# A change to a kernel

A Trainium2 kernel in raw Bass. Each change is traced through the code before it is run; then its result is given, and at the end why.

## The inputs

From the reference program:

~~~python
kernel_name = 'mk_conv_preact_d1_conv_nhwc64_5c4015'
_drawn_inputs = setup_inputs
def setup_inputs(seed: int = 0):
    np.random.seed(seed)
    _w = jnp.asarray
    def _rec_inputs():
        import jax
        import jax.numpy as jnp
        _gk = jax.random.key(seed)
        x = -0.0004039 + 1 * jax.random.normal(jax.random.fold_in(_gk, 1), (1, 512, 384, 64), jnp.float32)
        return x
    x = _rec_inputs()
    def _L0_conv_setup():
        import jax, jax.numpy as jnp
        import numpy as np
        INF = 1000000000.0
        EPS = 1e-05
        def layer_norm(x, g, b):
            mu = jnp.mean(x, axis=-1, keepdims=True)
            var = jnp.mean(jnp.square(x - mu), axis=-1, keepdims=True)
            return (x - mu) * jax.lax.rsqrt(var + EPS) * g + b
        key = jax.random.key(seed)
        ks = jax.random.split(key, 12)
        B, S, N = (1, 512, 384)
        c_in, c_hid, c_z, H = (64, 32, 128, 8)
        d = c_hid * H
        sc = lambda fan: 1.0 / np.sqrt(fan)
        return {'m': jax.random.normal(ks[0], (B, S, N, c_in), jnp.float32), 'z': jax.random.normal(ks[1], (B, N, N, c_z), jnp.float32), 'mask': jnp.ones((B, N, N), jnp.float32), 'gamma_m': jnp.ones((c_in,), jnp.float32), 'beta_m': jnp.zeros((c_in,), jnp.float32), 'gamma_z': jnp.ones((c_z,), jnp.float32), 'beta_z': jnp.zeros((c_z,), jnp.float32), 'w_z': jax.random.normal(ks[2], (c_z, H), jnp.float32) * sc(c_z), 'b_z': jnp.zeros((H,), jnp.float32), 'w_v': jax.random.normal(ks[3], (c_in, d), jnp.float32) * sc(c_in), 'b_v': jnp.zeros((d,), jnp.float32), 'w_g': jax.random.normal(ks[4], (c_in, d), jnp.float32) * sc(c_in), 'b_g': jnp.zeros((d,), jnp.float32), 'w_o': jax.random.normal(ks[5], (d, c_in), jnp.float32) * sc(d), 'b_o': jnp.zeros((c_in,), jnp.float32)}
    _L0_conv_all = _L0_conv_setup()
    _L0_conv_in = {k: v for k, v in _L0_conv_all.items() if k in ('z', 'mask', 'gamma_m', 'beta_m', 'gamma_z', 'beta_z', 'w_z', 'b_z', 'w_v', 'b_v', 'w_g', 'b_g', 'w_o', 'b_o', )}
    del _L0_conv_all
    return {
        "x": x,
        "L0_conv_z": _L0_conv_in["z"],
        "L0_conv_mask": _L0_conv_in["mask"],
        "L0_conv_gamma_m": _L0_conv_in["gamma_m"],
        "L0_conv_beta_m": _L0_conv_in["beta_m"],
        "L0_conv_gamma_z": _L0_conv_in["gamma_z"],
        "L0_conv_beta_z": _L0_conv_in["beta_z"],
        "L0_conv_w_z": _L0_conv_in["w_z"],
        "L0_conv_b_z": _L0_conv_in["b_z"],
        "L0_conv_w_v": _L0_conv_in["w_v"],
        "L0_conv_b_v": _L0_conv_in["b_v"],
        "L0_conv_w_g": _L0_conv_in["w_g"],
        "L0_conv_b_g": _L0_conv_in["b_g"],
        "L0_conv_w_o": _L0_conv_in["w_o"],
        "L0_conv_b_o": _L0_conv_in["b_o"],
    }
def setup_inputs(seed=0):
    import zlib
    import numpy as np
    out = dict(_drawn_inputs(seed))
    spreads = {'L0_conv_gamma_m': (1.0, 0.6),
     'L0_conv_beta_m': (0.0, 0.1),
     'L0_conv_gamma_z': (1.0, 0.6),
     'L0_conv_beta_z': (0.0, 2.0),
     'L0_conv_b_z': (0.0, 2.0),
     'L0_conv_b_v': (0.0, 0.1),
     'L0_conv_b_g': (0.0, 2.0),
     'L0_conv_b_o': (0.0, 0.1)}
    factors = {}
    for name, (base, spread) in spreads.items():
        noise = np.random.default_rng([zlib.crc32(name.encode()), seed]).standard_normal(out[name].shape)
        drawn = base * np.exp(spread * noise) if base else spread * noise
        out[name] = jnp.asarray(drawn.astype(out[name].dtype))
    for name, factor in factors.items():
        out[name] = (out[name] * factor).astype(out[name].dtype)
    return out
~~~

## The kernel

This version passes the check below. Parts that the changes do not touch are left out, as marked.

~~~python
from contextlib import ExitStack
import concourse.bass as bass
from concourse import mybir
F32 = mybir.dt.float32
F16 = mybir.dt.float16
I32 = mybir.dt.int32
ALU = mybir.AluOpType
ACT = mybir.ActivationFunctionType
AX_X = mybir.AxisListType.X
ABSMAX = bass.bass_isa.ReduceOp.absmax
P = 128
EPS = 1e-5
INF = 1e9
W_SCALE = 2.0 ** 14
W_TARGET = 2.0 ** 7
R = 8
# ... lines 17 to 23 stand in the diff
    H = w_z.shape[-1]
    D = w_v.shape[-1]
    HC = D // H
# ... lines 27 to 43 stand in the diff
    z_flat = z.rearrange("o (p t) k c -> p (o t k) c", t=T)
    mask_rows = mask.rearrange("o (p t) k -> p (o t) k", t=T)
    with ExitStack() as ctx:
        def sb(name, shape, dt):
            return ctx.enter_context(nc.sbuf_tensor(name, shape, dt))
        def sem(name):
            return ctx.enter_context(nc.semaphore(name))
        xa = sb("xa", [P, 2, R * T, C], F32)
        xs = sb("xs", [P, 2, R, T, 2 * C], F16)
        reg_a = sb("reg_a", [P, 4608], F32)
        reg_v = sb("reg_v", [P, 12288], F32)
        reg_g = sb("reg_g", [P, 9216], F32)
        reg_o = sb("reg_o", [P, 3072], F32)
        wth = sb("wth", [P, T, H, N], F16)
        reg_w = sb("reg_w", [P, 4608], F32)
        wtl = reg_w[:, :].bitcast(F16).rearrange("p (t h q) -> p t h q", t=T, h=H)
        xt = reg_a[:, 0:3072].bitcast(F16).rearrange("p (b q n) -> p b q n", b=2, q=PAIRS)
        sq = reg_a[:, 3072:4608].rearrange("p (r c) -> p r c", c=C)
        vh = reg_v[:, 0:6144].bitcast(F16).rearrange("p (b t h s c) -> p b t h s c", b=2, t=T, h=H, s=R)
        vl = reg_v[:, 6144:12288].bitcast(F16).rearrange("p (b t h s c) -> p b t h s c", b=2, t=T, h=H, s=R)
        gate = reg_g[:, 0:4096].rearrange("p (b s n) -> p b s n", b=2, s=R)
        gated = reg_g[:, 4096:8192].rearrange("p (b s n) -> p b s n", b=2, s=R)
        gth = reg_g[:, 8192:8704].bitcast(F16).rearrange("p (b n) -> p b n", b=2)
        gtl = reg_g[:, 8704:9216].bitcast(F16).rearrange("p (b n) -> p b n", b=2)
# ... lines 68 to 77 stand in the diff
        bvg = reg_w[0:1, 1024:1536]
        wfull = reg_w[:, 1536:2048]
        centre_m = reg_w[:, 2048:2176]
# ... lines 81 to 88 left out
        zb = sb("zb", [P, 3, ZB, CZ], F32)
        lraw = sb("lraw", [P, 512], F32)
        mk = sb("mk", [P, N], F32)
        tmp = zb[:, 0, :, :].rearrange("p a b -> p (a b)")[:, 0:GRP * NX * 2].rearrange("p (g x) -> p g x", g=GRP)
        gn = zb[:, 1, :, :].rearrange("p a b -> p (a b)")[:, 0:6 * GRP].rearrange("p (a g) -> p a g", a=6)
        ident = sb("ident", [P, P], F32)
# ... lines 95 to 103 left out
        bzo = sb("bzo", [P, H + C], F32)
# ... lines 105 to 114 left out
        ln_sum = sb("ln_sum", [P, R * T], F32)
        ln_mean = sb("ln_mean", [P, R * T], F32)
        ln_ssq = sb("ln_ssq", [P, R * T], F32)
        ln_var = sb("ln_var", [P, R * T], F32)
        ln_rstd = sb("ln_rstd", [P, R * T], F32)
        nmax = sb("nmax", [P, H], F32)
        esum = sb("esum", [P, H], F32)
        einv = sb("einv", [P, H], F32)
        bank = [ctx.enter_context(nc.psum_tensor(f"bank{i}", [P, 512], F32)) for i in range(8)]
        ps_o = bank[0:2]
        ps_xt = bank[2][:, 0:128].bitcast(F16)
        ps_gt, ps_v, ps_g, ps_p = bank[3], bank[4], bank[5], bank[6]
        ps_lg, ps_back, ps_w = bank[4], bank[5], bank[6:8]
# ... lines 128 to 134 stand in the diff
        consts = sem("consts")
        dlink = sem("dlink")
        prep_w = sem("prep_w")
# ... lines 138 to 141 left out
        zt_pe = sem("zt_pe")
# ... lines 143 to 146 left out
        bk_sb = sem("bk_sb")
        zst_done = sem("zst_done")
        xst_done = sem("xst_done")
        zvar_ready = sem("zvar_ready")
        zstd_ready = sem("zstd_ready")
        soft_in = sem("soft_in")
        soft_exp = sem("soft_exp")
        soft_w = sem("soft_w")
        wt_pe = sem("wt_pe")
        wh_sb = sem("wh_sb")
        wl_sb = sem("wl_sb")
# ... lines 158 to 161 left out
        gn_ready = sem("gn_ready")
        ln_shifted = sem("ln_shifted")
        ln_scaled = sem("ln_scaled")
        ln_summed = sem("ln_summed")
        ln_mean_ok = sem("ln_mean_ok")
        ln_centred = sem("ln_centred")
        ln_squared = sem("ln_squared")
        ln_ssummed = sem("ln_ssummed")
        ln_var_ok = sem("ln_var_ok")
        ln_rstd_ok = sem("ln_rstd_ok")
        ln_normed = sem("ln_normed")
        xhi_done = sem("xhi_done")
# ... lines 174 to 185 left out
        gt_pe = sem("gt_pe")
        gth_sb = sem("gth_sb")
        gtl_sb = sem("gtl_sb")
# ... lines 189 to 199 stand in the diff
            with eng.Fori(0, LOOPS) as it:
                for c in range(FIRST, FIRST + PERIOD):
                    step(it, c)
            for c in range(FIRST, FIRST + STEPS + 5 - TAIL):
                step(LOOPS, c)
        def exists(it, c, shift):
            return not isinstance(it, int) or 0 <= PERIOD * it + c + shift < STEPS
        def wait(eng, s, it, per, n):
            if isinstance(it, int):
# ... lines 209 to 215 stand in the diff
            sp.dma_start(wvg[:, 0:D], w_v).then_inc(par_load, 16)
            sp.dma_start(wvg[:, D:2 * D], w_g).then_inc(par_load, 16)
            sp.dma_start(bvg[:, 0:D], b_v.rearrange("(a n) -> a n", a=1)).then_inc(par_load, 16)
            sp.dma_start(bvg[:, D:2 * D], b_g.rearrange("(a n) -> a n", a=1)).then_inc(par_load, 16)
            sp.dma_start(wo[:, :, :], w_o.rearrange("(a p) n -> p a n", a=2)).then_inc(par_load, 16)
            sp.dma_start(wz[:, :], w_z).then_inc(par_load, 16)
            sp.dma_start(vec[:, 0:1], gamma_z.rearrange("(p a) -> p a", a=1)).then_inc(par_load, 16)
            sp.dma_start(vec[:, 1:2], beta_z.rearrange("(p a) -> p a", a=1)).then_inc(par_load, 16)
            sp.dma_start(vec[0:C, 2:3], gamma_m.rearrange("(p a) -> p a", a=1)).then_inc(par_load, 16)
            sp.dma_start(vec[0:C, 3:4], beta_m.rearrange("(p a) -> p a", a=1)).then_inc(par_load, 16)
            sp.dma_start(brow[:, 0:H], b_z.rearrange("(a n) -> a n", a=1)).then_inc(par_load, 16)
            sp.dma_start(brow[:, H:H + C], b_o.rearrange("(a n) -> a n", a=1)).then_inc(par_load, 16)
            def at(n, size):
# ... lines 229 to 257 stand in the diff
            def load_res(row, slot):
                sp.dma_start(ob[:, slot, :, :, :].rearrange("p s t c -> p s (t c)"),
# ... lines 260 to 266 stand in the diff
                sp.wait_ge(xhi_done, m - 1)
                sp.wait_ge(xlo_done, m - 1)
                load_x(m * R, m % 2)
            def serve(it, e, more_x, more_res):
                row, row_x, row_res = (at(it * 2 + (e + d), R) for d in (0, 4, 2))
                normed, ended, stored = at(it * 2 + (e + 3), 1), at(it * 2 + (e + 1), T), at(it + 1, 16)
                if more_x:
                    sp.wait_ge(xhi_done, normed)
                    sp.wait_ge(xlo_done, normed)
                    load_x(row_x, e)
                sp.wait_ge(fin_sb, ended)
                sp.dma_start(out_rows[:, bass.ds(row, R), :],
                             ob[:, e, :, :, :].rearrange("p s t c -> p s (t c)")).then_inc(out_store[e], 16)
                sp.wait_ge(out_store[e], stored)
# ... lines 281 to 289 left out
        def _(pool):
            pool.memset(ident[:, :], 0.0).then_inc(consts, 1)
# ... lines 292 to 309 left out
            pool.memset(eps_c[:, :], EPS).then_inc(consts, 1)
            pool.memset(mhalf[:, :], -0.5).then_inc(consts, 1)
            for b in range(2):
                pool.memset(xs[:, b, :, :, C - 1:C], 1.0).then_inc(xs_const, 1)
                pool.memset(xs[:, b, :, :, 2 * C - 1:2 * C], 0.0).then_inc(xs_const, 1)
            pool.wait_ge(wmax_ready, 1)
# ... lines 316 to 322 stand in the diff
            rstd_b = gn_rstd[:, :].unsqueeze(1).broadcast_to([P, R * T, C])
            bo_b = bzo[:, H:H + C].unsqueeze(1).broadcast_to([P, R * T, C])
            lnm_b = ln_mean[:, :].unsqueeze(2).broadcast_to([P, R * T, C])
            lnr_b = ln_rstd[:, :].unsqueeze(2).broadcast_to([P, R * T, C])
            def normalise(it, e):
                a = xa[:, e, :, :]
                wait(pool, xa_load[e], it, 16, 16)
                pool.tensor_tensor(a, a, mean_b, op=ALU.subtract).then_inc(ln_shifted, 1)
                wait(pool, ln_shifted, it, 2, e + 1)
                pool.tensor_tensor(a, a, rstd_b, op=ALU.mult).then_inc(ln_scaled, 1)
                wait(pool, ln_mean_ok, it, 2, e + 1)
                pool.tensor_tensor(a, a, lnm_b, op=ALU.subtract).then_inc(ln_centred, 1)
                wait(pool, ln_var_ok, it, 2, e + 1)
                pool.tensor_tensor(ln_rstd[:, :], ln_var[:, :], mhalf[:, :], op=ALU.pow).then_inc(ln_rstd_ok, 1)
                wait(pool, ln_rstd_ok, it, 2, e + 1)
                pool.tensor_tensor(a, a, lnr_b, op=ALU.mult).then_inc(ln_normed, 1)
                wait(pool, xhi_done, it, 2, e + 1)
                lo = xs[:, e, :, :, C:2 * C - 1].rearrange("p s t c -> p (s t) c")
                hi = xs[:, e, :, :, 0:C - 1].rearrange("p s t c -> p (s t) c")
                pool.tensor_tensor(lo, a[:, :, 0:C - 1], hi, op=ALU.subtract).then_inc(xlo_done, 1)
            def residual(it, e):
                r = ob[:, e, :, :, :].rearrange("p s t c -> p (s t) c")
                wait(pool, res_load[e], it, 16, 16)
                pool.tensor_tensor(r, r, bo_b, op=ALU.add).then_inc(res_ready, 1)
            normalise(0, 0)
            with pool.Fori(0, NG // 2 - 1) as it:
# ... lines 349 to 351 left out
                residual(it, 1)
            normalise(NG // 2 - 1, 1)
            residual(NG // 2 - 1, 0)
# ... lines 355 to 363 stand in the diff
                            wait(act, lg_pe, i, ITER, n - 1)
                            for j in range(4):
                                wait(act, zt_pe, i, 4 * ITER, 4 * n + j + 1)
                                act.activation(ztr[:, b % 2, j, :], bank[j][:, :], ACT.Copy).then_inc(zt_sb, 1)
                        if b:
# ... lines 369 to 390 stand in the diff
                    q = c - 4
                    wait(act, gt_pe, it, PERIOD, q + 1)
                    wait(act, p_pe, it, PERIOD, q - 1)
                    act.activation(gth[:, q % 2, :], ps_gt[:, :], ACT.Copy).then_inc(gth_sb, 1)
                if exists(it, c, 12):
                    q = c + 12
                    t, sp_ = q % PAIRS // 4, q % 4
                    wait(act, v_pe, it, PERIOD, q + 1)
                    if q % PAIRS == 0:
                        wait(act, o_pe, it, PERIOD, q - PAIRS)
# ... lines 401 to 403 left out
                if exists(it, c, 4):
                    q = c + 4
                    wait(act, g_pe, it, PERIOD, q + 1)
                    if q % 4 == 0:
                        wait(act, gated_sb, it, PERIOD, q - 4)
                    act.activation(gate[:, q // 4 % 2, 2 * (q % 4):2 * (q % 4) + 2, :]
                                   .rearrange("p s n -> p (s n)"), ps_g[:, :], ACT.Sigmoid,
                                   scale=wback[:, 1:2]).then_inc(g_sb, 1)
# ... lines 412 to 424 stand in the diff
            links = [0]
            def link(ins):
                ins.then_inc(dlink, 1)
                links[0] += 1
                dve.wait_ge(dlink, links[0])
            dve.wait_ge(par_load, 12 * 16)
            dve.wait_ge(consts, 16)
            dve.tensor_copy(ident16[:, :], ident[:, :])
            dve.tensor_tensor(centre_m[:, :], ident[:, :], mean_m[:, :], op=ALU.subtract)
# ... lines 434 to 453 left out
            dve.tensor_scalar(wback[:, :], wpow[:, :], 1.0 / W_TARGET, None, ALU.mult)
            link(dve.tensor_scalar(wscale[:, :], wscale[:, :], W_TARGET, None, ALU.mult))
            dve.tensor_tensor(oscale[:, :], wback[:, 0:1], wback[:, 2:3], op=ALU.mult)
            for i in range(2):
                dve.tensor_scalar(wvg_hi[:, i * D:(i + 1) * D], wfull[:, i * D:(i + 1) * D], wscale[:, i:i + 1],
                                  None, ALU.mult)
            link(dve.tensor_scalar(wo_hi[:, :, :], wo[:, :, :], wscale[:, 2:3], None, ALU.mult))
            for i in range(2):
                dve.scalar_tensor_tensor(wvg_lo[:, i * D:(i + 1) * D], wfull[:, i * D:(i + 1) * D],
# ... lines 463 to 471 stand in the diff
                        dve.tensor_copy(
                            lg[:, t, :, bass.ds(i * (ITER * ZB) + b * ZB, ZB)]
                            .rearrange("p h (j k) -> p h j k", k=4),
# ... lines 475 to 529 stand in the diff
            link(dve.tensor_scalar(gn[:, 0, :], gn[:, 0, :], 1.0 / cnt, None, ALU.mult))
            nop = dve.tensor_copy(gn[:, 1, :], gn[:, 0, :])
            nop.then_inc(gn_part, 1)
            link(dve.tensor_tensor(tmp, xst3[:, :, :, 1], gn[:, 0, :].unsqueeze(2).broadcast_to([P, GRP, cnt]),
                                   op=ALU.subtract))
            link(dve.tensor_tensor(tmp, tmp, tmp, op=ALU.mult))
            link(dve.tensor_reduce(gn[:, 2, :], tmp, axis=AX_X, op=ALU.add))
            link(dve.tensor_reduce(gn[:, 3, :], xst3[:, :, :, 2], axis=AX_X, op=ALU.add))
            link(dve.scalar_tensor_tensor(gn[:, 2, :], gn[:, 2, :], float(XB), gn[:, 3, :], ALU.mult, ALU.add))
            dve.wait_ge(gn_mm, 1)
            for e in range(2):
                dve.tensor_copy(gn_mean[:, :].rearrange("p (g e) -> p g e", e=2)[:, :, e], ps_w[1][:, 0:GRP])
            link(dve.tensor_tensor(gn[:, 3, :], gn[:, 0, :], ps_w[1][:, 0:GRP], op=ALU.subtract))
            link(dve.tensor_tensor(gn[:, 3, :], gn[:, 3, :], gn[:, 3, :], op=ALU.mult))
            dve.scalar_tensor_tensor(gn[:, 2, :], gn[:, 2, :], 1.0 / (cnt * XB), gn[:, 3, :],
                                     ALU.mult, ALU.add).then_inc(gn_part, 1)
            dve.wait_ge(gn_mm, 2)
            dve.tensor_scalar(gn[:, 4, :], ps_w[1][:, GRP:2 * GRP], EPS, None, ALU.add).then_inc(gn_var, 1)
            dve.wait_ge(gn_std, 1)
            link(dve.reciprocal(gn[:, 3, :], gn[:, 5, :]))
# ... lines 550 to 555 stand in the diff
                    q = c + 13
                    wait(dve, xt_pe, it, PERIOD, q + 1)
                    if q % PAIRS == 0:
                        wait(dve, g_pe, it, PERIOD, q - PAIRS)
                    dve.tensor_copy(xt[:, two(q), q % PAIRS, :], ps_xt).then_inc(xt_sb, 1)
                if exists(it, c, -4):
                    q = c - 4
                    wait(dve, gth_sb, it, PERIOD, q + 1)
                    dve.tensor_tensor(gtl[:, q % 2, :], ps_gt[:, :], gth[:, q % 2, :], op=ALU.subtract)\
                       .then_inc(gtl_sb, 1)
                if exists(it, c, 0):
                    q, f, hp = c, c // 4, c % 4
                    wait(dve, o_pe, it, PERIOD, q + 1)
                    if hp == 0:
                        wait(dve, g_sb, it, PERIOD, q + 4)
                        wait(dve, gt_pe, it, PERIOD, q - 4)
                    heads = slice(2 * hp * (D // H), (2 * hp + 2) * (D // H))
                    dve.scalar_tensor_tensor(gated[:, f % 2, :, heads],
                                             ps_o[q % 2][:, :].rearrange("p (s n) -> p s n", s=R), 1.0 / W_SCALE,
                                             gate[:, f % 2, :, heads], ALU.mult, ALU.mult).then_inc(gated_sb, 1)
                if exists(it, c, 12):
                    q = c + 12
                    t, sp_ = q % PAIRS // 4, q % 4
                    wait(dve, vh_sb, it, PERIOD, q + 1)
                    view = lambda v: v[:, two(q), t, :, 2 * sp_:2 * sp_ + 2, :].rearrange("p h s c -> p s h c")
                    dve.tensor_tensor(view(vl), ps_v[:, :].rearrange("p (s h c) -> p s h c", s=2, h=H), view(vh),
                                      op=ALU.subtract).then_inc(vl_sb, 1)
                if c % 4 == 0 and exists(it, c, -8):
                    f = c // 4 - 2
                    t, n = f % T, f // T
                    wait(dve, p_pe, it, PERIOD, 4 * f + 4)
                    wait(dve, res_ready, it, 2, n + 1)
                    o = ob[:, n % 2, :, t, :]
                    dve.scalar_tensor_tensor(o, ps_p[:, :].rearrange("p (s c) -> p s c", s=R), oscale[:, 0:1], o,
                                             ALU.mult, ALU.add).then_inc(fin_sb, 1)
# ... lines 591 to 606 stand in the diff
            mm = nc.tensor.matmul
            pe.wait_ge(consts, 16)
            pe.wait_ge(prep_w, 1)
# ... lines 610 to 612 left out
            mm(bank[7][:, 0:H], centre_m[:, :], wz_g[:, :], start=True, stop=True)
            mm(bank[7][:, H:2 * H], beta_zb[:, :], wz[:, :], start=True, stop=False)
            mm(bank[7][:, H:2 * H], ones_row[:, :], brow[:, 0:H], start=False, stop=True)
# ... lines 616 to 624 stand in the diff
                            wait(pe, z_load[b % 3], i, 32, 16 * (n // 3 + 1))
                            for j in range(4):
                                wait(pe, zt_sb, i, 4 * ITER, 4 * n + j - 3)
                                for k in range(4):
                                    last = nc.tensor.transpose(bank[j][:, k * P:(k + 1) * P],
                                                               zb[:, b % 3, 4 * j + k, :], ident[:, :])
                                last.then_inc(zt_pe, 1)
                        if b >= 2:
                            wait(pe, lg_sb, i, ITER, n - 1)
                            wait(pe, bk_sb, i, ITER, n - 2)
                            for k in range(4):
                                last = nc.tensor.transpose(ps_back[:, k * P:(k + 1) * P],
                                                           lraw[:, k * P:(k + 1) * P], ident[:, :])
                            last.then_inc(bk_pe, 1)
                        if 1 <= b <= ITER:
                            wait(pe, zt_sb, i, 4 * ITER, 4 * n)
                            wait(pe, lg_sb, i, ITER, n - 1)
                            for j in range(4):
# ... lines 643 to 664 stand in the diff
                two = lambda off: (off % PERIOD) // PAIRS
                def average(hh):
                    q, t, h = c, c % PAIRS // 4, 2 * (c % 4) + hh
                    for k in range(T):
                        w_hi, w_lo = wth[:, k, h, t * P:(t + 1) * P], wtl[:, k, h, t * P:(t + 1) * P]
                        v_hi, v_lo = vh[:, two(q), k, h, :, :], vl[:, two(q), k, h, :, :]
                        o = ps_o[q % 2][:, :].rearrange("p (s h c) -> p h s c", s=R, h=2)[:, hh, :, :]
                        mm(o, w_hi, v_hi, start=k == 0, stop=False)
                        mm(o, w_hi, v_lo, start=False, stop=False)
                        last = mm(o, w_lo, v_hi, start=False, stop=k == T - 1)
                    if hh == 1:
                        last.then_inc(o_pe, 1)
                if exists(it, c, 0):
                    wait(pe, gated_sb, it, PERIOD, c - 1)
                    if c % PAIRS == 0:
                        wait(pe, vh_sb, it, PERIOD, c + PAIRS)
                        wait(pe, vl_sb, it, PERIOD, c + PAIRS)
                    average(0)
                if exists(it, c, 13):
                    q = c + 13
                    t, sp_ = q % PAIRS // 4, q % 4
                    if q % PAIRS == 0:
                        wait(pe, xhi_done, it, 2, q // PAIRS + 1)
                        wait(pe, xlo_done, it, 2, q // PAIRS + 1)
                    wait(pe, xt_sb, it, PERIOD, q)
                    for s in range(2):
                        last = nc.tensor.transpose(ps_xt[:, s * P:(s + 1) * P], xs[:, two(q), 2 * sp_ + s, t, :],
                                                   ident16[:, :])
                    last.then_inc(xt_pe, 1)
                if exists(it, c, -4):
                    q = c - 4
                    if q % 4 == 0:
                        wait(pe, gated_sb, it, PERIOD, q + 4)
                    wait(pe, gtl_sb, it, PERIOD, q)
                    for s in range(2):
                        for a in range(2):
                            blk = gated[:, q // 4 % 2, 2 * (q % 4) + s, a * P:(a + 1) * P]
                            last = nc.tensor.transpose(ps_gt[:, (2 * s + a) * P:(2 * s + a + 1) * P], blk,
                                                       ident[:, :])
                    last.then_inc(gt_pe, 1)
                if exists(it, c, 0):
                    average(1)
                for shift, ps, done, free, off in ((12, ps_v, v_pe, vl_sb, 0), (4, ps_g, g_pe, g_sb, D)):
                    if exists(it, c, shift):
                        q = c + shift
                        wait(pe, xt_sb, it, PERIOD, q + 1)
                        wait(pe, free, it, PERIOD, q)
                        for s in range(2):
                            x_t = xt[:, two(q), q % PAIRS, s * P:(s + 1) * P]
                            mm(ps[:, s * D:(s + 1) * D], x_t, wvg_hi[:, off:off + D], start=True, stop=False)
                            last = mm(ps[:, s * D:(s + 1) * D], x_t, wvg_lo[:, off:off + D], start=False, stop=True)
                        last.then_inc(done, 1)
                if exists(it, c, -5):
                    q = c - 5
                    wait(pe, gtl_sb, it, PERIOD, q + 1)
                    if q % 4 == 0:
                        wait(pe, fin_sb, it, 2 * T, q // 4)
                    for s in range(2):
                        o = ps_p[:, (2 * (q % 4) + s) * C:(2 * (q % 4) + s + 1) * C]
                        for a in range(2):
# ... lines 725 to 728 left out
                            last = mm(o, g_lo, wo_hi[:, a, :], start=False, stop=a == 1)
                    last.then_inc(p_pe, 1)
# ... lines 731 to 746 left out
~~~

## The check

Each version is built for the chip and then run in the instruction-level simulator with its race detector on. The run must end, and the outputs must be finite and agree with the reference within bounds. A version can fail by a data race, a semaphore race, a deadlock, NaN or inf, wrong values, a read of memory that it has not written, or a refusal by the build. The simulator fills memory that was never written with NaN and refuses most reads of bytes that still belong to an earlier tile.

## Change 1, to the kernel above

~~~diff
--- before.py
+++ after.py
@@ -17,7 +17,7 @@
 PAIRS = 12
 PERIOD = 2 * PAIRS
 FIRST = 8
-AHEAD = 21
+AHEAD = 13
 def pair_weighted(nc, x, z, mask, gamma_m, beta_m, gamma_z, beta_z, w_z, b_z, w_v, b_v, w_g, b_g, w_o, b_o, out):
     _, S, N, C = x.shape
     CZ = z.shape[-1]
@@ -27,17 +27,18 @@
     T = N // P
     NG = S // R
     STEPS = NG * PAIRS
-    LOOPS = (STEPS - AHEAD - FIRST) // PERIOD
+    LOOPS = (STEPS - 21 - FIRST) // PERIOD
     TAIL = FIRST + LOOPS * PERIOD
     assert (T, C, CZ, H, D) == (3, 64, 128, 8, 256)
     ZB = 16
     ITER = 6
     QT_LOOPS = N // (ZB * ITER)
     NB = T * QT_LOOPS * ITER
-    XB = 64
+    XB = 128
     NX = S * N // P // XB
+    PIECES = 4
     GRP = 32
-    assert NX == 2 * T * QT_LOOPS
+    assert NX == T * QT_LOOPS
     x_rows = x.rearrange("o s (p t) c -> p (o s) (t c)", t=T)
     out_rows = out.rearrange("o s (p t) c -> p (o s) (t c)", t=T)
     x_flat = x.rearrange("o s n c -> (o s n c)").rearrange("(p f) -> p f", p=P)
@@ -68,10 +69,10 @@
         ob = reg_o[:, :].rearrange("p (b s t c) -> p b s t c", b=2, s=R, t=T)
         xst = reg_a[:, 0:GRP * NX * 6].rearrange("p (g x s) -> p g x s", g=GRP, x=NX)
         xst3 = reg_a[:, 0:GRP * NX * 6].rearrange("p (g x s) -> p g x s", g=GRP, s=3)
-        xch = reg_v[:, 0:2 * XB * C].rearrange("p (b n g e) -> p b n g e", b=2, n=XB, g=GRP)
+        xch = reg_v[:, 0:XB * C].rearrange("p (n g e) -> p n g e", n=XB, g=GRP)
         ztr = reg_v[:, 8192:12288].rearrange("p (b j n) -> p b j n", b=2, j=4)
         lg = reg_g[:, :].rearrange("p (t h k) -> p t h k", t=T, h=H)
-        zst = reg_o[:, 0:2304].rearrange("p (k s) -> p k s", s=6)
+        zst = reg_o[:, 0:3 * N].rearrange("p (k s) -> p k s", s=3)
         zq = reg_o[:, 2304:2304 + 2 * N].rearrange("p (a k) -> p a k", a=2)
         wvg = reg_w[0:C, 0:512]
         wvg_g = reg_w[0:C, 512:1024]
@@ -128,7 +129,7 @@
         par_load = sem("par_load")
         mask_load = sem("mask_load")
         z_load = [sem(f"z_load{i}") for i in range(3)]
-        xc_load = [sem(f"xc_load{i}") for i in range(2)]
+        xc_load = sem("xc_load")
         xa_load = [sem(f"xa_load{i}") for i in range(2)]
         res_load = [sem(f"res_load{i}") for i in range(2)]
         out_store = [sem(f"out_store{i}") for i in range(2)]
@@ -189,11 +190,13 @@
         p_pe = sem("p_pe")
         fin_sb = sem("fin_sb")
         block = ctx.enter_context(nc.Block())
-        def passes(eng, t, body):
-            if t == 0:
-                body(0)
-            with eng.Fori(1 if t == 0 else 0, QT_LOOPS) as i:
-                body(i)
+        loop_start = [0]
+        def passes(eng, body):
+            body(0, True)
+            loop_start[0] = 1
+            with eng.Fori(1, QT_LOOPS) as i:
+                body(i, False)
+            loop_start[0] = 0
         def steps(eng, step):
             for c in range(-AHEAD, FIRST):
                 step(0, c)
@@ -209,7 +212,7 @@
                 if per * it + n > 0:
                     eng.wait_ge(s, per * it + n)
             else:
-                assert per + n > 0
+                assert per * loop_start[0] + n > 0
                 eng.wait_ge(s, it * per + n)
         @block.sync
         def _(sp):
@@ -229,29 +232,31 @@
                 return n * size if isinstance(n, int) else sp.snap(n * size)
             def load_z(k, slot):
                 sp.dma_start(zb[:, slot, :, :], z_flat[:, bass.ds(k, ZB), :]).then_inc(z_load[slot], 16)
-            def load_chunk(f, slot):
-                sp.dma_start(xch[:, slot, :, :, :].rearrange("p n g e -> p (n g e)"),
-                             x_flat[:, bass.ds(f, XB * C)]).then_inc(xc_load[slot], 16)
-            for n in range(3):
-                load_z(n * ZB, n)
-            for n in range(2):
-                load_chunk(n * XB * C, n)
-            with sp.Fori(0, T * QT_LOOPS - 1) as i:
+            def load_chunk(f, part):
+                size = XB * C // PIECES
+                sp.dma_start(xch.rearrange("p n g e -> p (n g e)")[:, part * size:(part + 1) * size],
+                             x_flat[:, bass.ds(f + part * size, size)]).then_inc(xc_load, 16)
+            def feed(i, last):
                 for b in range(ITER):
                     k = at(i * ITER + (b + 3), ZB)
                     turned, measured = at(i * ITER + (b + 1), 4), at(i * ITER + (b + 1), 1)
-                    sp.wait_ge(zt_pe, turned)
-                    sp.wait_ge(zst_done, measured)
-                    load_z(k, b % 3)
-                for e in range(2):
-                    f = at(i * 2 + (e + 2), XB * C)
-                    measured = at(i * 2 + (e + 1), 1)
-                    sp.wait_ge(xst_done, measured)
-                    load_chunk(f, e)
-            for n in range(NB - 3, NB):
-                sp.wait_ge(zt_pe, 4 * (n - 2))
-                sp.wait_ge(zst_done, n - 2)
-                load_z(n * ZB, n % 3)
+                    if b in (0, 2):
+                        f, taken = at(i, XB * C), at(i, 1)
+                    if not (last and b >= ITER - 3):
+                        sp.wait_ge(zt_pe, turned)
+                        sp.wait_ge(zst_done, measured)
+                        load_z(k, b % 3)
+                    if b in (0, 2):
+                        if not isinstance(i, int) or i:
+                            sp.wait_ge(xst_done, taken)
+                        load_chunk(f, b)
+                        load_chunk(f, b + 1)
+            for n in range(3):
+                load_z(n * ZB, n)
+            feed(0, False)
+            with sp.Fori(1, T * QT_LOOPS - 1) as i:
+                feed(i, False)
+            feed(T * QT_LOOPS - 1, True)
             def load_x(row, slot):
                 sp.dma_start(xa[:, slot, :, :].rearrange("p (s t) c -> p s (t c)", t=T),
                              x_rows[:, bass.ds(row, R), :]).then_inc(xa_load[slot], 16)
@@ -260,7 +265,7 @@
                              x_rows[:, bass.ds(row, R), :]).then_inc(res_load[slot], 16)
             load_x(0, 0)
             load_x(R, 1)
-            sp.wait_ge(soft_in, T)
+            sp.wait_ge(soft_in, 2 * T)
             for m in range(2):
                 load_res(m * R, m)
             for m in range(2, 4):
@@ -316,7 +321,7 @@
             pool.partition_all_reduce(wmaxa[:, :], wmax[:, :], P, ABSMAX).then_inc(wmaxa_ready, 1)
             for t in range(T):
                 if t:
-                    pool.wait_ge(soft_in, t)
+                    pool.wait_ge(soft_in, 2 * t)
                 pool.dma_start(mk[:, :], mask_rows[:, t, :]).then_inc(mask_load, 16)
             pool.wait_ge(gn_ready, 2)
             mean_b = gn_mean[:, :].unsqueeze(1).broadcast_to([P, R * T, C])
@@ -355,9 +360,23 @@
             residual(NG // 2 - 1, 1)
         @block.scalar
         def _(act):
-            w_done = 0
+            def deviation(t):
+                act.wait_ge(zvar_ready, t + 1)
+                act.activation(zq[:, 1, :], zq[:, 0, :], ACT.Sqrt).then_inc(zstd_ready, 1)
+            def exponentials(t, half):
+                act.wait_ge(soft_in, 2 * t + half + 1)
+                for h in range(4 * half, 4 * half + 4):
+                    act.activation(lg[:, t, h, :], lg[:, t, h, :], ACT.Exp, bias=nmax[:, h:h + 1],
+                                   accum_out=esum[:, h:h + 1]).then_inc(soft_exp, 1)
+            def weights_hi(t, half):
+                for k in range(T):
+                    w = (2 * t + half) * T + k
+                    act.wait_ge(wt_pe, w + 1)
+                    act.activation(wth[:, k, 4 * half:4 * half + 4, t * P:(t + 1) * P],
+                                   ps_w[w % 2][:, :].rearrange("p (h q) -> p h q", h=4), ACT.Copy)\
+                       .then_inc(wh_sb, 1)
             for t in range(T):
-                def turn(i, t=t):
+                def turn(i, first, t=t):
                     for b in range(ITER + 1):
                         n = t * QT_LOOPS * ITER + b
                         if b < ITER:
@@ -369,22 +388,30 @@
                             wait(act, lg_pe, i, ITER, n)
                             wait(act, bk_pe, i, ITER, n - 1)
                             act.activation(lraw[:, :], ps_lg[:, :], ACT.Copy).then_inc(lg_sb, 1)
-                passes(act, t, turn)
-                act.wait_ge(zvar_ready, t + 1)
-                act.activation(zq[:, 1, :], zq[:, 0, :], ACT.Sqrt).then_inc(zstd_ready, 1)
-                act.wait_ge(soft_in, t + 1)
-                for h in range(H):
-                    act.activation(lg[:, t, h, :], lg[:, t, h, :], ACT.Exp, bias=nmax[:, h:h + 1],
-                                   accum_out=esum[:, h:h + 1]).then_inc(soft_exp, 1)
-                for k in range(T):
-                    for h in range(0, H, 4):
-                        act.wait_ge(wt_pe, w_done + 1)
-                        act.activation(wth[:, k, h:h + 4, t * P:(t + 1) * P],
-                                       ps_w[w_done % 2][:, :].rearrange("p (h q) -> p h q", h=4), ACT.Copy)\
-                           .then_inc(wh_sb, 1)
-                        w_done += 1
+                        if first and t:
+                            if b == 0:
+                                deviation(t - 1)
+                            if b in (2, 3):
+                                exponentials(t - 1, b - 2)
+                            if b in (4, 5):
+                                weights_hi(t - 1, b - 4)
+                passes(act, turn)
+            def square(m):
+                act.activation(sq, xa[:, m % 2, :, :], ACT.Square).then_inc(ln_squared, 1)
+            def store_hi(m):
+                act.activation(xs[:, m % 2, :, :, 0:C - 1].rearrange("p s t c -> p (s t) c"),
+                               xa[:, m % 2, :, 0:C - 1], ACT.Copy).then_inc(xhi_done, 1)
             act.wait_ge(gn_var, 1)
             act.activation(gn[:, 5, :], gn[:, 4, :], ACT.Sqrt).then_inc(gn_std, 1)
+            deviation(T - 1)
+            exponentials(T - 1, 0)
+            act.wait_ge(ln_centred, 1)
+            square(0)
+            exponentials(T - 1, 1)
+            weights_hi(T - 1, 0)
+            act.wait_ge(ln_normed, 1)
+            store_hi(0)
+            weights_hi(T - 1, 1)
             def step(it, c):
                 two = lambda off: (off % PERIOD) // PAIRS
                 if exists(it, c, -4):
@@ -412,13 +439,12 @@
                 m, at = (c + 7) // PAIRS + 1, (c + 7) % PAIRS
                 if at == 0 and exists(it, c, 19):
                     wait(act, ln_centred, it, 2, m + 1)
-                    act.activation(sq, xa[:, m % 2, :, :], ACT.Square).then_inc(ln_squared, 1)
+                    square(m)
                 m, at = (c + 3) // PAIRS + 1, (c + 3) % PAIRS
                 if at == 0 and exists(it, c, 15):
                     wait(act, ln_normed, it, 2, m + 1)
                     wait(act, xt_pe, it, PERIOD, PAIRS * (m - 1))
-                    act.activation(xs[:, m % 2, :, :, 0:C - 1].rearrange("p s t c -> p (s t) c"),
-                                   xa[:, m % 2, :, 0:C - 1], ACT.Copy).then_inc(xhi_done, 1)
+                    store_hi(m)
             steps(act, step)
         @block.vector
         def _(dve):
@@ -463,9 +489,44 @@
                                          wscale[:, i:i + 1], wvg_hi[:, i * D:(i + 1) * D], ALU.mult, ALU.subtract)
             dve.scalar_tensor_tensor(wo_lo[:, :, :], wo[:, :, :], wscale[:, 2:3], wo_hi[:, :, :],
                                      ALU.mult, ALU.subtract).then_inc(w_ready, 1)
-            w_done = 0
+            def variance(t):
+                dve.wait_ge(zst_done, (t + 1) * QT_LOOPS * ITER)
+                dve.tensor_scalar(zq[:, 0, :], zst[:, :, 2], 1.0 / CZ, EPS, ALU.mult, ALU.add)\
+                   .then_inc(zvar_ready, 1)
+                dve.wait_ge(zvar_ready, t + 1)
+            def scale_rows(t):
+                dve.wait_ge(mask_load, 16 * (t + 1))
+                link(dve.tensor_scalar(mk[:, :], mk[:, :], -1.0, INF, ALU.add, ALU.mult))
+                dve.wait_ge(zstd_ready, t + 1)
+                link(dve.reciprocal(zq[:, 0, :], zq[:, 1, :]))
+            def biased(t, half):
+                hs = slice(4 * half, 4 * half + 4)
+                dve.wait_ge(bk_sb, (t + 1) * QT_LOOPS * ITER)
+                link(dve.tensor_tensor(lg[:, t, hs, :], lg[:, t, hs, :],
+                                       zq[:, 0, :].unsqueeze(1).broadcast_to([P, 4, N]), op=ALU.mult))
+                for h in range(4 * half, 4 * half + 4):
+                    last = dve.scalar_tensor_tensor(lg[:, t, h, :], lg[:, t, h, :], bzo[:, h:h + 1], mk[:, :],
+                                                    ALU.add, ALU.add)
+                link(last)
+                dve.tensor_reduce(nmax[:, hs], lg[:, t, hs, :], axis=AX_X, op=ALU.max, negate=True)\
+                   .then_inc(soft_in, 1)
+            def normalised(t, half):
+                hs = slice(4 * half, 4 * half + 4)
+                dve.wait_ge(soft_exp, H * t + 4 * half + 4)
+                link(dve.reciprocal(einv[:, hs], esum[:, hs]))
+                link(dve.tensor_scalar(einv[:, hs], einv[:, hs], W_SCALE, None, ALU.mult))
+                dve.tensor_tensor(lg[:, t, hs, :], lg[:, t, hs, :],
+                                  einv[:, hs].unsqueeze(2).broadcast_to([P, 4, N]), op=ALU.mult)\
+                   .then_inc(soft_w, 1)
+            def weights_lo(t, half):
+                for k in range(T):
+                    w = (2 * t + half) * T + k
+                    dve.wait_ge(wh_sb, w + 1)
+                    at = (slice(None), k, slice(4 * half, 4 * half + 4), slice(t * P, (t + 1) * P))
+                    dve.tensor_tensor(wtl[at], ps_w[w % 2][:, :].rearrange("p (h q) -> p h q", h=4), wth[at],
+                                      op=ALU.subtract).then_inc(wl_sb, 1)
             for t in range(T):
-                def measure(i, t=t):
+                def measure(i, first, t=t):
                     def keep_logits(b):
                         n = t * QT_LOOPS * ITER + b
                         wait(dve, bk_pe, i, ITER, n + 1)
@@ -475,55 +536,38 @@
                             ps_back[:, :].rearrange("p (k j h) -> p h j k", k=4, j=4)[:, 0:H, :, :])\
                            .then_inc(bk_sb, 1)
                     for b in range(ITER):
+                        if first and t:
+                            if b == 0:
+                                variance(t - 1)
+                            if b == 1:
+                                scale_rows(t - 1)
+                            if b in (1, 2):
+                                biased(t - 1, b - 1)
+                            if b in (3, 4):
+                                normalised(t - 1, b - 3)
+                            if b == 5:
+                                weights_lo(t - 1, 0)
                         n = t * QT_LOOPS * ITER + b
                         wait(dve, z_load[b % 3], i, 32, 16 * (n // 3 + 1))
-                        for k in range(ZB):
-                            last = dve.bn_stats(zst[:, bass.ds(i * (ITER * ZB) + (b * ZB + k), 1), :]
-                                                .rearrange("p k s -> p (k s)"), zb[:, b % 3, k, :])
+                        for k in range(0, ZB, 2):
+                            last = dve.bn_stats(zst[:, bass.ds(i * (ITER * ZB) + (b * ZB + k), 2), :]
+                                                .rearrange("p k s -> p (k s)"),
+                                                zb[:, b % 3, k:k + 2, :].rearrange("p k c -> p c k"))
                         last.then_inc(zst_done, 1)
                         if b >= 2:
                             keep_logits(b - 2)
-                    for e in range(2):
-                        m = t * QT_LOOPS * 2 + e
-                        wait(dve, xc_load[e], i, 16, 16 * (m // 2 + 1))
-                        for g in range(GRP):
-                            last = dve.bn_stats(xst[:, g, bass.ds(i * 2 + m, 1), :]
-                                                .rearrange("p x s -> p (x s)"), xch[:, e, :, g, :])
-                        last.then_inc(xst_done, 1)
-                        keep_logits(ITER - 2 + e)
-                passes(dve, t, measure)
-                dve.wait_ge(zst_done, (t + 1) * QT_LOOPS * ITER)
-                dve.wait_ge(bk_sb, (t + 1) * QT_LOOPS * ITER)
-                link(dve.tensor_tensor(zq[:, 0, :], zst[:, :, 1], zst[:, :, 4], op=ALU.subtract))
-                link(dve.scalar_tensor_tensor(zq[:, 1, :], zq[:, 0, :], 0.25, zq[:, 0, :], ALU.mult, ALU.mult))
-                link(dve.tensor_tensor(zq[:, 0, :], zst[:, :, 2], zst[:, :, 5], op=ALU.add))
-                link(dve.scalar_tensor_tensor(zq[:, 0, :], zq[:, 0, :], 1.0 / CZ, zq[:, 1, :], ALU.mult, ALU.add))
-                dve.tensor_scalar(zq[:, 0, :], zq[:, 0, :], EPS, None, ALU.add).then_inc(zvar_ready, 1)
-                dve.wait_ge(mask_load, 16 * (t + 1))
-                link(dve.tensor_scalar(mk[:, :], mk[:, :], -1.0, INF, ALU.add, ALU.mult))
-                dve.wait_ge(zstd_ready, t + 1)
-                link(dve.reciprocal(zq[:, 0, :], zq[:, 1, :]))
-                link(dve.tensor_tensor(lg[:, t, :, :], lg[:, t, :, :],
-                                       zq[:, 0, :].unsqueeze(1).broadcast_to([P, H, N]), op=ALU.mult))
-                for h in range(H):
-                    last = dve.scalar_tensor_tensor(lg[:, t, h, :], lg[:, t, h, :], bzo[:, h:h + 1], mk[:, :],
-                                                    ALU.add, ALU.add)
-                link(last)
-                dve.tensor_reduce(nmax[:, :], lg[:, t, :, :], axis=AX_X, op=ALU.max, negate=True)\
-                   .then_inc(soft_in, 1)
-                dve.wait_ge(soft_exp, H * (t + 1))
-                link(dve.reciprocal(einv[:, :], esum[:, :]))
-                link(dve.tensor_scalar(einv[:, :], einv[:, :], W_SCALE, None, ALU.mult))
-                dve.tensor_tensor(lg[:, t, :, :], lg[:, t, :, :],
-                                  einv[:, :].unsqueeze(2).broadcast_to([P, H, N]), op=ALU.mult).then_inc(soft_w, 1)
-                for k in range(T):
-                    for h in range(0, H, 4):
-                        dve.wait_ge(wh_sb, w_done + 1)
-                        w_hi = wth[:, k, h:h + 4, t * P:(t + 1) * P]
-                        w_lo = wtl[:, k, h:h + 4, t * P:(t + 1) * P]
-                        dve.tensor_tensor(w_lo, ps_w[w_done % 2][:, :].rearrange("p (h q) -> p h q", h=4), w_hi,
-                                          op=ALU.subtract).then_inc(wl_sb, 1)
-                        w_done += 1
+                    if first and t:
+                        weights_lo(t - 1, 1)
+                    m = t * QT_LOOPS
+                    keep_logits(ITER - 2)
+                    wait(dve, xc_load, i, 16 * PIECES, 16 * PIECES * (m + 1))
+                    for g in range(GRP):
+                        last = dve.bn_stats(xst[:, g, bass.ds(i + m, 1), :].rearrange("p x s -> p (x s)"),
+                                            xch[:, :, g, :])
+                        if g == GRP // 2:
+                            keep_logits(ITER - 1)
+                    last.then_inc(xst_done, 1)
+                passes(dve, measure)
             cnt = 2 * NX
             dve.wait_ge(xst_done, NX)
             link(dve.tensor_reduce(gn[:, 0, :], xst3[:, :, :, 1], axis=AX_X, op=ALU.add))
@@ -550,6 +594,31 @@
             for e in range(2):
                 dve.tensor_copy(gn_rstd[:, :].rearrange("p (g e) -> p g e", e=2)[:, :, e], gn[:, 3, :])\
                    .then_inc(gn_ready, 1)
+            def mean_of(m):
+                dve.tensor_reduce(ln_sum[:, :], xa[:, m % 2, :, :], axis=AX_X, op=ALU.add).then_inc(ln_summed, 1)
+            def variance_of(m):
+                dve.tensor_reduce(ln_ssq[:, :], sq, axis=AX_X, op=ALU.add).then_inc(ln_ssummed, 1)
+            def mean_out():
+                dve.tensor_scalar(ln_mean[:, :], ln_sum[:, :], 1.0 / C, None, ALU.mult).then_inc(ln_mean_ok, 1)
+            def variance_out():
+                dve.tensor_scalar(ln_var[:, :], ln_ssq[:, :], 1.0 / C, EPS, ALU.mult, ALU.add)\
+                   .then_inc(ln_var_ok, 1)
+            variance(T - 1)
+            scale_rows(T - 1)
+            biased(T - 1, 0)
+            dve.wait_ge(ln_scaled, 1)
+            mean_of(0)
+            dve.wait_ge(ln_summed, 1)
+            mean_out()
+            biased(T - 1, 1)
+            dve.wait_ge(ln_squared, 1)
+            variance_of(0)
+            dve.wait_ge(ln_ssummed, 1)
+            variance_out()
+            normalised(T - 1, 0)
+            normalised(T - 1, 1)
+            weights_lo(T - 1, 0)
+            weights_lo(T - 1, 1)
             def step(it, c):
                 two = lambda off: (off % PERIOD) // PAIRS
                 if exists(it, c, 13):
@@ -591,16 +660,15 @@
                 m, at = (c + 9) // PAIRS + 1, (c + 9) % PAIRS
                 if at == 0 and exists(it, c, 21):
                     wait(dve, ln_scaled, it, 2, m + 1)
-                    dve.tensor_reduce(ln_sum[:, :], xa[:, m % 2, :, :], axis=AX_X, op=ALU.add).then_inc(ln_summed, 1)
+                    mean_of(m)
                     wait(dve, ln_summed, it, 2, m + 1)
-                    dve.tensor_scalar(ln_mean[:, :], ln_sum[:, :], 1.0 / C, None, ALU.mult).then_inc(ln_mean_ok, 1)
+                    mean_out()
                 m, at = (c + 6) // PAIRS + 1, (c + 6) % PAIRS
                 if at == 0 and exists(it, c, 18):
                     wait(dve, ln_squared, it, 2, m + 1)
-                    dve.tensor_reduce(ln_ssq[:, :], sq, axis=AX_X, op=ALU.add).then_inc(ln_ssummed, 1)
+                    variance_of(m)
                     wait(dve, ln_ssummed, it, 2, m + 1)
-                    dve.tensor_scalar(ln_var[:, :], ln_ssq[:, :], 1.0 / C, EPS, ALU.mult, ALU.add)\
-                       .then_inc(ln_var_ok, 1)
+                    variance_out()
             steps(dve, step)
         @block.tensor
         def _(pe):
@@ -616,9 +684,18 @@
             mm(bank[7][:, 2 * H:2 * H + C], ones_row[:, :], brow[:, H:H + C], start=True, stop=True)\
                 .then_inc(wprod, 1)
             pe.wait_ge(w_ready, 1)
-            w_done = 0
+            def turn_weights(t, half):
+                pe.wait_ge(soft_w, 2 * t + half + 1)
+                for k in range(T):
+                    w = (2 * t + half) * T + k
+                    if w >= 2:
+                        pe.wait_ge(wl_sb, w - 1)
+                    for j in range(4):
+                        blk = lg[:, t, 4 * half + j, :].rearrange("p (k t) -> p t k", t=T)[:, k, :]
+                        last = nc.tensor.transpose(ps_w[w % 2][:, j * P:(j + 1) * P], blk, ident[:, :])
+                    last.then_inc(wt_pe, 1)
             for t in range(T):
-                def logits(i, t=t):
+                def logits(i, first, t=t):
                     for b in range(ITER + 2):
                         n = t * QT_LOOPS * ITER + b
                         if b < ITER:
@@ -643,22 +720,17 @@
                                 last = mm(ps_lg[32 * j:32 * j + 32, :], wzc[:, :], ztr[:, (b - 1) % 2, j, :],
                                           start=True, stop=True)
                             last.then_inc(lg_pe, 1)
-                passes(pe, t, logits)
-                pe.wait_ge(soft_w, t + 1)
-                for k in range(T):
-                    for h in range(0, H, 4):
-                        if w_done >= 2:
-                            pe.wait_ge(wl_sb, w_done - 1)
-                        for j in range(4):
-                            blk = lg[:, t, h + j, :].rearrange("p (k t) -> p t k", t=T)[:, k, :]
-                            last = nc.tensor.transpose(ps_w[w_done % 2][:, j * P:(j + 1) * P], blk, ident[:, :])
-                        last.then_inc(wt_pe, 1)
-                        w_done += 1
-            pe.wait_ge(wl_sb, w_done)
+                        if first and t and b in (4, 5):
+                            turn_weights(t - 1, b - 4)
+                passes(pe, logits)
+            pe.wait_ge(wl_sb, 2 * T * (T - 1))
             for i, src in enumerate((1, 2)):
                 pe.wait_ge(gn_part, i + 1)
                 mm(ps_w[1][:, i * GRP:(i + 1) * GRP], mean_m[:, :], gn[:, src, :], start=True, stop=True)\
                     .then_inc(gn_mm, 1)
+            pe.wait_ge(gn_ready, 2)
+            turn_weights(T - 1, 0)
+            turn_weights(T - 1, 1)
             pe.wait_ge(bk_sb, NB)
             pe.wait_ge(xs_const, 4)
             def step(it, c):
~~~

### Trace

1. Hunks in order.
- `AHEAD` 21→13; `LOOPS` keeps 21.
- `XB`=128, `NX`=12, `PIECES`=4.
- `xch` becomes one buffer, `reg_v` 0:8192. `zst` becomes [384,3] at `reg_o` 0:1152.
- One `xc_load` semaphore.
- `passes` peels pass 0 for every t; the assert uses `loop_start`.
- SP: `feed` loads the chunk in four pieces; `soft_in` wait 2T.
- Pool: `soft_in` wait 2t.
- ACT: softmax of t-1 moves into the first pass of t in halves; t=2 follows `gn_std`; `square(0)` and `store_hi(0)` are hoisted.
- DVE: the same halving; paired `bn_stats`; one chunk per pass; LayerNorm of m=0 hoisted.
- PE: `turn_weights` at b=4,5; t=2 follows `gn_ready`.

2. Loop counts. STEPS=768, LOOPS=739//24=30, TAIL=728, as before. The blocks gated by shifts 21, 19, 18, 15 at c=-21, -19, -18, -15 (m=0) leave the prologue and are exactly the hoisted ones. m=1 falls at c=-9, -7, -6, -3, still inside. The assert `per * loop_start[0] + n > 0` meets n=-3 with per 24 inside `passes`: positive. In `steps` `loop_start` is 0 and c≥8; the smallest printed case is `fin_sb` with q//4=1 at c=9. Holds.

3. `xch` and `xc_load`. NX=196608/128/128=12=T·QT_LOOPS. `xch` ends at 8192, where `ztr` starts. DVE waits 64·(i+m+1): chunk 0→64, chunk 11→768. Can pieces of chunk n+1 fill the count of chunk n? `sp.wait_ge(xst_done, taken)` requires n+1, incremented on the last `bn_stats` of chunk n, which follows the wait at 64(n+1). Every waited value equals all issued increments, which avoids the shared-semaphore trap in the Trainium skill, DMA: Bandwidth & Descriptors. `xst` needs 32·12·6=2304 floats; cnt·XB=24·128=3072=1536·2 elements per group and partition. Each `bn_stats` reads 256 elements, e alternating.

4. SP progress. `feed(i)` at b=0 waits `zst_done`≥6i+1 and then `xst_done`≥i, met at the end of DVE pass i-1. Pieces 2,3 go at b=2, after `zst_done`≥6i+3; DVE waits for them only after b=5. The last feed loads z blocks 69–71 and skips b≥3: 72=NB blocks. No cycle.

5. Paired `bn_stats`. The input `p k c -> p c k` alternates rows k and k+1; the six outputs fill two rows of three. The passing code's use of columns 1, 4, 2, 5 and of `xst3` shows two triples, with XB elements each from an [n, e] stream, consistent with an even/odd split. Column 2 is then each row's squared deviation sum, and /CZ+EPS gives the variance. The Trainium skill does not say how `bn_stats` splits; the layout is inferred.

6. Reuse of `zst`, `zq`, `mk`. `variance(t-1)` reads `zst`, then `dve.wait_ge(zvar_ready, t + 1)` precedes the new `bn_stats` writes. The reciprocal into `zq[:,0]` follows `zstd_ready`. The next `variance` overwrites `zq[:,0]` after linked readers. Pool reloads `mk` for t after `soft_in`≥2t, the second half of t-1, whose `mk` reads are linked. Closed.

7. Cross-engine cycle in a first pass, t=1, base n=24. ACT b=0: turns, then `deviation(0)` needs `zvar_ready`, DVE's first act. DVE b=1,2: `biased` waits `bk_sb`≥24, done in the previous pass. ACT `exponentials` at b=2,3 need `soft_in` 1,2. DVE b=2 `keep_logits(0)` needs `bk_pe` 25, from PE b=2, which needs `lg_sb` 25 (ACT b=1) and z block 26, already loaded. DVE b=3 `normalised(0,0)` needs `soft_exp` 4 (ACT b=2). `keep_logits(1)` needs PE b=3: z block 27 needs `zst_done` 25; `lg_sb` 26 comes before the exps of ACT b=2. DVE b=4 needs `soft_exp` 8 (ACT b=3, whose `bk_pe` 26 comes from PE b=3).

8. Weights in that pass. PE b=4 `turn_weights(0,0)`: `soft_w` 1; w=2 waits `wl_sb`≥1, from DVE b=5. DVE reaches b=5 through `keep_logits(2)`, needing `bk_pe` 27, issued at PE b=4 before `turn_weights`. `weights_lo` needs `wh_sb` 1 from ACT b=4, whose earlier waits are `zt_pe` of block 28 and `lg_pe` 28, both at PE b=4 ahead of the weights, and `bk_pe` 27. PE b=5: block 29 needs `zst_done` 27; `bk_sb` 27 done; `lg_sb` 28 done. w=3 needs `wl_sb` 2; w=4 needs 3; w=5 needs 4, from `weights_lo(0,1)` after DVE b=5's `keep_logits(3)`, needing `bk_pe` 28, issued ahead. ACT b=5 supplies `wh_sb` 4–6. No deadlock. Banks 6,7: ACT read precedes DVE read by `wh_sb`; PE rewrite waits `wl_sb`≥w-1.

9. `esum`, `nmax`, `einv`. Halves are disjoint columns. `nmax` of t is rewritten after `soft_exp` waits of t-1; `esum` is rewritten after `soft_in`, which follows the linked reciprocal.

10. `wtl` aliases `reg_w`, which holds `wvg`, `wfull`, `centre_m`. `weights_lo` follows `wh_sb`, hence PE past `w_ready` and its early matmuls; no earlier than before.

11. Group-norm tail. `tmp` and `gn` lie in `zb` slots 0,1. DVE's `bn_stats` reads precede `xst_done`; PE's reads of blocks 69, 70 precede `bk_pe` 72, waited in `keep_logits(5)`. The `tmp` view has GRP·24 elements, matching cnt. PE writes bank 7 after `wl_sb`≥12. The rewrite of banks 6,7 waits `gn_ready`≥2; DVE's bank 7 reads end before `gn_var`→`gn_std`, with links between. Lines 550–555 show the second increment only on SBUF copies. Closed.

12. Hoisted LayerNorm and aliases. `square(0)` writes `sq`, `reg_a` 3072:4608, clear of `xst` 0:2304. Pool reaches `normalise` after the mask load for t=2 (`soft_in`≥4) and `gn_ready`. DVE: `biased(2,0)`→`ln_scaled`→`mean_out`→`biased(2,1)`→`ln_squared`; ACT: exp half 0, `ln_centred`, square, exp half 1 (`soft_in` 6), `weights_hi(2,0)` needs `wt_pe` 13–15. w=14 needs `wl_sb` 13, after `normalised` ×2, needing `soft_exp` 24 and `ln_ssummed`. `ln_normed` comes from Pool after `variance_out`. No cycle. `load_res` overwrites `zst`/`zq` after `soft_in`≥6, which follows every `zq` reader. `xhi_done` 1 still gates Pool's read and SP's reload of `xa`; `mean_of(0)` precedes through `ln_mean_ok`.

13. Main loop against the prologue. `xt` overwrites `xst` after DVE's linked reads. `vh` overlays `xch`; ACT's write follows `gn_var`, hence `xst_done`. `vl` overlays `ztr`; PE reads ended before `bk_pe` 72. `gate` and `gth` overlay `lg`: ACT's first write follows `wt_pe` 18. Do PE's `average` reads of `wth`/`wtl` for t=2 have an order, now that its `wl_sb` waits stop at 16? At c=0 PE waits `vh_sb` and `vl_sb`≥12, increments issued later on ACT and DVE than the weight writes. The earlier version had an explicit wait on 18; now the order for the last two, w=16 and w=17, is only by later same-engine increments. The Trainium skill, PSUM — Partial Sum Buffer, states these queues are strict FIFO. `ps_p` in bank 6 (first at c=5) follows `gtl_sb`, a later DVE increment than the w=16 read. This dependence on FIFO engines remains the soft spot.

14. Weighing. No cycle, count mismatch or unwritten read was found. The riskiest accesses are PE's reads of `wtl` for t=2, closed by `wait(pe, vl_sb, it, PERIOD, c + PAIRS)` on an in-order queue, and the paired `bn_stats` operand, whose split is inferred. Forecast: the version passes; a race report or a build refusal are the remaining risks.

Verdict before the run: it passes the check (chance of passing: 66 in 100).

### Result

The version passed the check.

## Why change 1 passed

A near version failed with a data race:

~~~text
RaceCondition: Single-core race (core 0)
WRITE(reg_o) without proper synchronization with prior op READ(reg_o) which is DVE instruction #370, but this WRITE is only synchronized with DVE instructions through #336.
Prior Instruction I-2683 : DVE TensorScalarPtr wait:S[zst_done]>=24 out=[dt.float32@reg_o_set+2304:[[3072, 128], [1, 384]]] in=[dt.float32@reg_o_set+2:[[3072, 128], [3, 384]], 0.0078125, 0.00001] op0=AluOpType.mult reverse0=False op1=AluOpType.add reverse1=False apply_transpose=False is_tensor_scalar_addr=False is_scalar_tensor_tensor=False is_tensor_tensor_scan=False negate_second_output=False  update:S[zvar_ready]++1
[cut]
~~~

From that version to this one:

~~~diff
--- before.py
+++ after.py
@@ -494,4 +494,5 @@
                 dve.tensor_scalar(zq[:, 0, :], zst[:, :, 2], 1.0 / CZ, EPS, ALU.mult, ALU.add)\
                    .then_inc(zvar_ready, 1)
+                dve.wait_ge(zvar_ready, t + 1)
             def scale_rows(t):
                 dve.wait_ge(mask_load, 16 * (t + 1))
~~~

The weakest place is `zst` in `reg_o`. The change moves the variance of block t-1 into the first pass of block t, so `variance(t - 1)` at `b == 0` reads `zst[:, :, 2]` over all 384 rows and the next DVE instructions are the `bn_stats` that overwrite `zst` for block t. Their only other wait, on `z_load`, says nothing about that read.

The line `dve.wait_ge(zvar_ready, t + 1)` holds DVE until the read has completed. The near version lacked it. Its message names the prior read as I-2683, waiting on `zst_done`>=24 (t=0: 1·4·6), input at `reg_o_set+2` with step 3 and count 384, constant 0.0078125 = 1/128, output at 2304 (`zq[:, 0, :]`), incrementing `zvar_ready`. The write is cut from the message; besides the `bn_stats` the printed code writes those bytes only through `ob`, by `load_res` and what follows it, and `load_res` waits for `soft_in`≥6, so the write is a `bn_stats` into `zst` of block 1, synchronised only through #336 while the read is #370.

The rule comes from the message: a DVE write needs a semaphore path or an explicit drain after an earlier DVE read of the same bytes, even on one engine. The Trainium skill, VectorE: DVE Perf Modes, measures the same-engine hazard for read-after-write only; harm from this write-after-read on a chip is not run. The original kernel was protected by `link` waits and `zstd_ready` between its `zst` reads and the next pass.

The trace in hindsight. Step 6 decided it, by quoting `dve.wait_ge(zvar_ready, t + 1)` ahead of the new `bn_stats` writes.

Step 13 holds. Its case differs from the near version, where no wait covered the read at all: here PE waits on `vh_sb` and `vl_sb`≥12, increments of ACT and DVE instructions issued after the writes of `wth` and `wtl`. The message counts synchronisation "through" an instruction number, and the pass shows the detector accepted PE's reads of `wth` and `wtl` for t=2; the chip case is not run.

Step 5 rested on a guess about `bn_stats`; the pass settles it for the simulator. Step 10 rested on left-out parameter setup.

To carry over. When a change moves a DVE read of a buffer directly ahead of DVE writes that refill it, check for a wait that covers the read's completion, or an explicit drain, between them; program order on the engine did not satisfy the race detector here.
